# A change to a kernel

A Trainium2 kernel in raw Bass. Each change is traced through the code before it is run; then its result is given, and at the end why.

## The inputs

From the reference program:

~~~python
kernel_name = 'mk_conv_seq_d2_conv_nhwc256_r4_544317'
~~~

The reference program's inputs, by name, type and shape:

~~~text
x: float32 [4, 16, 16, 64]
L0_conv_gn_scale: float32 [64]
L0_conv_gn_bias: float32 [64]
L0_conv_w_qkv: float32 [64, 192]
L0_conv_w_out: float32 [64, 64]
L0_conv_b_out: float32 [64]
L1_conv_gamma: float32 [64]
L1_conv_beta: float32 [64]
L1_conv_Wq: float32 [64, 64]
L1_conv_bq: float32 [64]
L1_conv_Wk: float32 [64, 64]
L1_conv_bk: float32 [64]
L1_conv_Wv: float32 [64, 64]
L1_conv_bv: float32 [64]
L1_conv_Wp: float32 [64, 64]
L1_conv_bp: float32 [64]
~~~

## The kernel

This version passes the check below. Parts that the changes do not touch are left out, as marked.

~~~python
from contextlib import ExitStack
import numpy as np
import concourse.bass as bass
from concourse import mybir
F32 = mybir.dt.float32
F32R = mybir.dt.float32r
ALU = mybir.AluOpType
ACT = mybir.ActivationFunctionType
AX_X = mybir.AxisListType.X
B, N, C = 4, 256, 64
HALF = 128
HEADS = 4
HD = C // HEADS
PAIRS = HEADS // 2
GROUPS = 8
# ... lines 16 to 23 stand in the diff
def _place(*names_and_widths):
    for name, width in names_and_widths:
        _cols[name] = (_width[0], _width[0] + width)
        _width[0] += width
    return _width[0]
BN = 6
# ... lines 30 to 48 stand in the diff
    with ExitStack() as ctx:
        def sb(name, shape, dt=F32):
            return ctx.enter_context(nc.sbuf_tensor(name, shape, dt))
        def sem(name):
            return ctx.enter_context(nc.semaphore(name))
        par = sb("par", [128, WIDTH])
        def P(name):
            a, z = _cols[name]
            return par[:, a:z]
# ... lines 58 to 76 stand in the diff
        share_r = sb("share_r", [C, 128], F32R)
        idle = sb("idle", [128, 128], mybir.dt.bfloat16)
        eye = sb("eye", [128, 128])
        warm = sb("warm", [128, 1])
        half = sb("half", [C, B])
        bn = sb("bn", [C, 2, B, 6])
# ... lines 83 to 85 left out
        rstd = sb("rstd", [C, 2, B])
        sc = sb("sc", [C, 2, B])
# ... lines 88 to 95 stand in the diff
        ot = sb("ot", [128, B, N])
        rden = sb("rden", [128, B, 8])
        rn = sb("rn", [128, B, 8, 32])
        rt = sb("rt", [128, B, N])
        xn1 = sb("xn1", [C, B, N])
        xs1 = sb("xs1", [128, B, N], F32R)
        qs1 = sb("qs1", [128, B, N], F32R)
        kh1, kl1 = sb("kh1", [128, B, N], F32R), sb("kl1", [128, B, N], F32R)
        vn = sb("vn", [128, B, 2, 2, C + 1])
        nmax1 = sb("nmax1", [128, B, 2], F32R)
# ... lines 106 to 113 stand in the diff
        x_in = [sem(f"x_in{i}") for i in range(2)]
        a_in, b_in, c_in = sem("a_in"), sem("b_in"), sem("c_in")
        out_sent = sem("out_sent")
        const_ready = sem("const_ready")
# ... lines 118 to 124 stand in the diff
        var_ready, rstd_ready = sem("var_ready"), sem("rstd_ready")
# ... lines 126 to 133 stand in the diff
        pv_made, y_made = sem("pv_made"), sem("y_made")
        ot_ready, rden_ready, rn_ready, rt_ready = sem("ot_ready"), sem("rden_ready"), sem("rn_ready"), sem("rt_ready")
        xn1_ready, xhi1_ready, xs1_ready = sem("xn1_ready"), sem("xhi1_ready"), sem("xs1_ready")
        xs1_early = sem("xs1_early")
        q1_made, k1_made, vn_made = sem("q1_made"), sem("k1_made"), sem("vn_made")
        q1_hi, k1_hi, vn_ready = sem("q1_hi"), sem("k1_hi"), sem("vn_ready")
        q1_ready, k1_ready = sem("q1_ready"), sem("k1_ready")
        s1_made, s1_max = sem("s1_made"), sem("s1_max")
# ... lines 142 to 159 stand in the diff
            return slice(t * HALF, (t + 1) * HALF)
        def o1_tile(b, *half):
            tiles = 2 - len(half)
            return bank("PV1", b, *half)[:, 0, 0:tiles * (C + 1)].rearrange("p (t c) -> p t c", t=tiles)
        CHAINS = [(0, 0, 1), (0, 1, B)] + [(1, b, b + 1) for b in range(B)]
        CHAINS0 = len(CHAINS) - B
        def chain_of(layer, b):
            return next(i for i, (l, a, z) in enumerate(CHAINS) if l == layer and a <= b < z)
# ... lines 168 to 181 left out
        def _(pool):
# ... lines 183 to 192 left out
            nc.gpsimd.memset(half[:], -0.5).then_inc(const_ready, 1)
            nc.gpsimd.memset(share[:], 1 / 32).then_inc(const_ready, 1)
            nc.gpsimd.memset(v0[:], 1.0).then_inc(const_ready, 1)
# ... lines 196 to 248 stand in the diff
            act.dma_start(par[:, END_A:END_B], params[:, END_A:END_B]).then_inc(b_in, 16)
            act.wait_ge(idle_ready, 1)
# ... lines 251 to 264 stand in the diff
                act.wait_ge(c_in, 16)
                nc.scalar.copy(w1_h[:], wide1()).then_inc(w1_hi, 1)
# ... lines 267 to 274 stand in the diff
                nc.scalar.activation(xs0[0:C, 0, :], xin[:, 0, :], ACT.Identity,
                                     bias=tb[:, 0, 0:1], scale=sc[:, 0, 0:1]).then_inc(xhi_ready, 1)
            def x_norm(b):
                act.wait_ge(x_in[1], 16)
                act.wait_ge(sc_ready, chain_of(0, b) + 1)
                act.wait_ge(tb_ready, chain_of(0, b) + 1)
                nc.scalar.activation(xn0[:, b, :], xin[:, b, :], ACT.Identity,
                                     bias=tb[:, 0, b:b + 1], scale=sc[:, 0, b:b + 1]).then_inc(xn_ready, 1)
# ... lines 283 to 304 stand in the diff
                act.wait_ge(sc_ready, chain_of(1, b) + 1)
                act.wait_ge(tb_ready, chain_of(1, b) + 1)
                nc.scalar.activation(xn1[:, b, :], bank_y[0:C, 0:N], ACT.Identity,
                                     bias=tb[:, 1, b:b + 1], scale=sc[:, 1, b:b + 1]).then_inc(xn1_ready, 1)
            def x_hi1(b):
                act.wait_ge(xn1_ready, b + 1)
# ... lines 311 to 325 stand in the diff
                    nc.scalar.activation(pt1[:, b, :, token_tiles(half[0])], bank("T1", b, *half)[:, 0, :].rearrange("p (t n) -> p t n", t=2),
# ... lines 327 to 341 stand in the diff
            def then(ins):
                ins.then_inc(dve_step, 1)
                steps[0] += 1
                dve.wait_ge(dve_step, steps[0])
            def dve_then(ins):
                ins.then_inc(dve_step, 1)
# ... lines 348 to 369 stand in the diff
                for b in range(a, z):
                    ins = nc.vector.bn_aggr(mv[:, layer, b, :], hop_tile(i)[0:C, b - a].rearrange("p m s -> p (m s)"))
                ins.then_inc(var_ready, 1)
# ... lines 373 to 389 left out
            def x_norm(b):
                dve.wait_ge(tb_ready, 1)
                nc.vector.tensor_scalar(xn0[:, 0, :], xin[:, 0, :], sc[:, 0, 0:1], tb[:, 0, 0:1],
                                        ALU.mult, ALU.add).then_inc(xn_ready, 1)
            def x_lo(b):
                dve.wait_ge(xn_ready, 1)
                dve.wait_ge(xhi_ready, 1)
                nc.vector.tensor_tensor(xs0[C:128, 0, :], xn0[:, 0, :], xs0[0:C, 0, :].bitcast(F32),
# ... lines 398 to 421 stand in the diff
                dve.wait_ge(pv_made, b + 1)
                nc.vector.transpose(ot[:, b, :], bank_o[:, 0:N]).then_inc(ot_ready, 1)
            def out_denominator(b):
                dve.wait_ge(ot_ready, b + 1)
                nc.vector.reciprocal(rden[:, b, :], blocks(b)[:, :, HD]).then_inc(rden_ready, 1)
            def out_divided(b):
                dve.wait_ge(rden_ready, b + 1)
                dve.wait_ge(const_ready, 6)
                nc.vector.tensor_tensor(rn[:, b, :, 0:HD], blocks(b)[:, :, 0:HD],
                                        rden[:, b, :].unsqueeze(2).broadcast_to([128, 8, HD]), ALU.mult).then_inc(rn_ready, 1)
            def out_turned_back(b):
                dve.wait_ge(rn_ready, b + 1)
                nc.vector.transpose(rt[:, b, :], rn[:, b, :, :].rearrange("p k r -> p (k r)")).then_inc(rt_ready, 1)
            def blocks(b):
                return ot[:, b, :].rearrange("p (k r) -> p k r", r=32)
            def x_lo1(b):
                dve.wait_ge(xhi1_ready, b + 1)
                nc.vector.tensor_tensor(xs1[C:128, b, :], xn1[:, b, :], xs1[0:C, b, :].bitcast(F32),
# ... lines 440 to 450 stand in the diff
                if half:
                    nc.vector.tensor_reduce(nmax1[:, b, half[0]:half[0] + 1], bank("S1", b, *half)[:, 0, :], AX_X, ALU.max,
                                            negate=True).then_inc(s1_max, 1)
                else:
                    nc.vector.tensor_reduce(nmax1[:, b, :], bank("S1", b)[:, :, :], AX_X, ALU.max,
                                            negate=True).then_inc(s1_max, 1)
            def final(b, *half):
# ... lines 458 to 461 left out
                for i, t in enumerate(tiles):
                    ins = nc.vector.scalar_tensor_tensor(res[:, b, t, :], o1[:, i, 0:C], rden1[:, b, t:t + 1],
# ... lines 464 to 482 stand in the diff
                layer, a, z = CHAINS[i]
                pe.wait_ge(a_in, 16)
# ... lines 485 to 487 left out
                pe.wait_ge(const_ready, 1)
# ... lines 489 to 497 stand in the diff
                else:
                    pe.wait_ge(xs_ready, b)
            def x_split1(b):
                if b < LO1_POOL:
# ... lines 502 to 560 stand in the diff
                if b >= 1:
# ... lines 562 to 567 left out
            def y_input(b):
# ... lines 569 to 574 left out
                pe.matmul(bank_y[:, 0:N], wvn_h[:, 1:3, :].rearrange("p g c -> p (g c)"), xs0[:, b, :],
# ... lines 576 to 588 stand in the diff
                q_or_k1("Q1", b, 0, q1_made)
# ... lines 590 to 613 stand in the diff
                    mm = pe.matmul(o, q_t, kl1[:, b, :], start=False, stop=True)
# ... lines 615 to 621 stand in the diff
                    o, queries = o[:, 0, :].rearrange("p (t n) -> p t n", t=2), token_tiles(t)
                    pe.matmul(o, nmax1[:, b, t:t + 1].broadcast_to([128, 128]),
# ... lines 624 to 628 left out
                for j in range(2):
                    for part in (kh1, kl1):
                        mm = pe.matmul(o[:, j, :], part[:, b, token_tiles(j)], qs1[:, b, queries],
                                       start=False, stop=(j == 1 and part is kl1), skip_group_check=True)
                mm.then_inc(t1_made, 1)
# ... lines 634 to 640 stand in the diff
                        mm = pe.matmul(o1[:, i, :], pt1[:, b, j, token_tiles(t)], vn[:, b, j, 0, :],
                                       start=(j == 0), stop=(j == 1))
                mm.then_inc(pv1_made, 1)
            def keep_warm(times):
# ... lines 645 to 664 stand in the diff
    import concourse.bacc as bacc
    from concourse.bass_utils import run_bass_kernel_spmd
    params = np.zeros((128, WIDTH), np.float32)
    def put(name, value, rows=slice(0, 128)):
        a, z = _cols[name]
        params[rows, a:z] = value
    def twice(w):
        return np.concatenate([w, w], axis=0)
# ... lines 673 to 677 left out
    put("member", np.repeat(member, BN, axis=1), slice(0, C))
    for i, vec in ((V_SCALE0, L0_conv_gn_scale), (V_BIAS0, L0_conv_gn_bias),
# ... lines 680 to 694 stand in the diff
    put("p1", twice(np.asarray(L1_conv_Wp)))
    put("bp", np.asarray(L1_conv_bp)[None, :])
# ... lines 697 to 699 left out
    ins = [nc.dram_tensor(n, a.shape, mybir.dt.from_np(a.dtype), kind="ExternalInput").ap() for n, a in arrays.items()]
# ... lines 701 to 703 left out
~~~

## The check

Each version is built for the chip and then run in the instruction-level simulator with its race detector on. The run must end, and the outputs must be finite and agree with the reference within bounds. A version can fail by a data race, a semaphore race, a deadlock, NaN or inf, wrong values, a read of memory that it has not written, or a refusal by the build. The simulator fills memory that was never written with NaN and refuses most reads of bytes that still belong to an earlier tile.

## Change 1, to the kernel above

~~~diff
--- before.py
+++ after.py
@@ -16,8 +16,6 @@
 SCALE = float(C) ** -0.5
 EPS0, EPS1 = 1e-5, 1e-3
 HW = 32
-RING = 4
-PROJ = 2
 LO1_POOL = 3
 _cols = {}
 _width = [0]
@@ -30,19 +28,31 @@
 MEMBERS = C // GROUPS
 HOPW = MEMBERS * BN
 END_A = _place(("group", 128), ("vec", 16), ("member", HOPW))
-END_B = _place(("qkv0", 3 * C), ("ksub", 128))
-WIDTH = _place(("qk1", 2 * C), ("eye2", C), ("v1t", 2 * C), ("p1", C), ("bp", C), ("out0", C))
+END_B = _place(("qkv0", 3 * C))
+WIDTH = _place(("qk1", 2 * C), ("eye2", C), ("v1t", 2 * C), ("p1", C), ("bp", C), ("out0", 2 * C))
 V_SCALE0, V_BIAS0, V_SCALE1, V_BIAS1, V_BQ, V_BK, V_BV, V_QMASK = range(8)
 def _tiles(text):
     return tuple((name, *map(int, numbers)) for name, *numbers in (word.split(".") for word in text.split()))
-RING_TILES = _tiles("""
-    S.0.0 S.0.1 S.0.2 S.0.3 T.0.0 T.0.1 T.0.2 T.0.3 S.1.0 S.1.1 S.1.2 T.1.0 T.1.1 S.1.3
-    T.1.2 S.2.0 T.1.3 S.2.1 S.2.2 T.2.0 S.2.3 T.2.1 T.2.2 S.3.0 T.2.3 S.3.1 S.3.2 T.3.0 T.3.1 S.3.3
-    T.3.2 T.3.3 S1.0 S1.1 T1.0 T1.1 S1.2 PV1.0 PV1.1 T1.2 S1.3.0 S1.3.1 PV1.2 T1.3.0 T1.3.1 PV1.3.0
-    PV1.3.1""")
-PROJ_TILES = _tiles("""
-    K.0 Q.0 WV K.1 Q.1 V.0 Q.2 K.2 V.1 Q.3 K.3 V.2 V.3 Q1.0 K1.0 Q1.1 K1.1 VN.0 VN.1 Q1.2 K1.2 VN.2
-    Q1.3 K1.3 VN.3""")
+BANKS = tuple(map(_tiles, (
+    """
+        WV QK.1 S.1.3 T.0.3 S.2.3 T.2.2 T.3.0 T1.0 T1.1 K1.3 PV1.3.0
+    """,
+    """
+        QK.0 V.1 S.1.2 S.1.1 T.1.2 S.3.2 S.3.0 Q1.0 VN.0 Q1.1 PV1.0 T1.2 S1.3.1
+    """,
+    """
+        V.0 S.0.3 QK.3 T.1.1 T.2.3 T.3.1 S1.1 S1.2 PV1.2 PV1.3.1
+    """,
+    """
+        S.0.0 T.0.0 V.2 T.0.2 T.1.3 S.3.3 S.3.1 T.3.2 K1.1 Q1.2 Q1.3 T1.3.0
+    """,
+    """
+        S.0.1 T.0.1 S.1.0 S.2.0 S.2.2 T.2.0 K1.0 VN.1 VN.2 VN.3 T1.3.1
+    """,
+    """
+        S.0.2 QK.2 V.3 S.2.1 T.1.0 T.2.1 T.3.3 S1.0 K1.2 PV1.1 S1.3.0
+    """,
+)))
 def tokens(dram):
     return dram.rearrange("b h w c -> b (h w) c").rearrange("b (p t) c -> p b (t c)", t=2)
 def build(nc, x, params, out):
@@ -58,19 +68,18 @@
         def V(i, rows=C):
             a = _cols["vec"][0] + i
             return par[0:rows, a:a + 1]
-        def wide0(i):
-            return P("qkv0")[:, i * C:(i + 1) * C].rearrange("p (m h d) -> p m h d", m=PAIRS, h=2).unsqueeze(3).broadcast_to(
-                [128, PAIRS, 2, 4, HD])
+        def wide0():
+            return P("qkv0")[:, 0:2 * C].rearrange("p (i h d) -> p i h d", i=2, h=HEADS).unsqueeze(3).broadcast_to(
+                [128, 2, HEADS, 2, HD])
         def wide1():
             return P("qk1").rearrange("p (i c) -> p i c", i=2).unsqueeze(2).broadcast_to([128, 2, 2, C])
         xin = sb("xin", [C, B, N])
-        wqk_h, wqk_l = (sb(n, [128, 2, PAIRS, 2, 4, HD], F32R) for n in ("wqk_h", "wqk_l"))
+        wqk_h, wqk_l = (sb(n, [128, 2, HEADS, 2, HD], F32R) for n in ("wqk_h", "wqk_l"))
         wv0_h, wv0_l = sb("wv0_h", [128, C], F32R), sb("wv0_l", [128, C], F32R)
         w1_h, w1_l = sb("w1_h", [128, 2, 2, C], F32R), sb("w1_l", [128, 2, 2, C], F32R)
         wvn_h = sb("wvn_h", [128, 3, C], F32R)
         wvp_l = sb("wvp_l", [128, C], F32R)
         ident = sb("ident", [128, 128], F32R)
-        ksub = sb("ksub", [128, 128], F32R)
         row = sb("row", [C, C])
         row_s = sb("row_s", [C, C], F32R)
         share = sb("share", [C, 128])
@@ -88,8 +97,8 @@
         tb = sb("tb", [C, 2, B])
         xn0 = sb("xn0", [C, B, N])
         xs0 = sb("xs0", [128, B, N], F32R)
-        qs = sb("qs", [128, B, PAIRS, N], F32R)
-        ks = sb("ks", [128, B, PAIRS, N], F32R)
+        qk = sb("qk", [128, B, 2, N], F32R)
+        kl = sb("kl", [128, B, N], F32R)
         v0 = sb("v0", [128, B, 2, HEADS, HW])
         nmax = sb("nmax", [128, B, HEADS, 2], F32R)
         pt = sb("pt", [128, B, HEADS, 2, N])
@@ -106,8 +115,7 @@
         pt1 = sb("pt1", [128, B, 2, N])
         rden1 = sb("rden1", [128, B, 2])
         res = sb("res", [128, B, 2, C])
-        ring = [ctx.enter_context(nc.psum_tensor(f"ring{i}", [128, 2, N], F32)) for i in range(RING)]
-        proj = [ctx.enter_context(nc.psum_tensor(f"proj{i}", [128, 512], F32)) for i in range(PROJ)]
+        banks = [ctx.enter_context(nc.psum_tensor(f"bank{i}", [128, 2, N], F32)) for i in range(len(BANKS))]
         bank_y = ctx.enter_context(nc.psum_tensor("bank_y", [128, 512], F32))
         bank_o = ctx.enter_context(nc.psum_tensor("bank_o", [128, 512], F32))
         HOP = N
@@ -118,7 +126,7 @@
         spread_zero = sem("spread_zero")
         idle_ready, eye_zero, eye_ready = sem("idle_ready"), sem("eye_zero"), sem("eye_ready")
         split_consts = sem("split_consts")
-        w0_hi, wq_lo, wk_lo, wv_lo = sem("w0_hi"), sem("wq_lo"), sem("wk_lo"), sem("wv_lo")
+        w0_hi, w0_lo, wv_hi, wv_lo = sem("w0_hi"), sem("w0_lo"), sem("wv_hi"), sem("wv_lo")
         w1_hi, w1_lo = sem("w1_hi"), sem("w1_lo")
         wvp_made, wvp_hi, wvp_ready = sem("wvp_made"), sem("wvp_hi"), sem("wvp_ready")
         spread_ready, spread_hop, nmean_ready = sem("spread_ready"), sem("spread_hop"), sem("nmean_ready")
@@ -126,8 +134,8 @@
         sc_ready, tb_ready = sem("sc_ready"), sem("tb_ready")
         xn_ready, xhi_ready = sem("xn_ready"), sem("xhi_ready")
         xs_ready0, xs_ready = sem("xs_ready0"), sem("xs_ready")
-        q_made, k_made, k_less, v_made = sem("q_made"), sem("k_made"), sem("k_less"), sem("v_made")
-        q_hi, k_hi = sem("q_hi"), sem("k_hi")
+        qk_made, v_made = sem("qk_made"), sem("v_made")
+        qk_hi = sem("qk_hi")
         q_ready, k_ready, v_ready = sem("q_ready"), sem("k_ready"), sem("v_ready")
         s_made, s_max = sem("s_made"), sem("s_max")
         t_made, exp_done = sem("t_made"), sem("exp_done")
@@ -142,18 +150,20 @@
         t1_made, exp1_done, pv1_made = sem("t1_made"), sem("exp1_done"), sem("pv1_made")
         res_ready = sem("res_ready")
         dve_step = sem("dve_step")
-        read_by = {"S": s_max, "T": exp_done, "S1": s1_max, "T1": exp1_done,
-                   "WV": wvp_ready, "Q": q_ready, "K": k_ready, "V": v_ready, "Q1": q1_ready,
-                   "K1": k1_ready, "VN": vn_ready, "PV1": res_ready}
+        read_by = {"S": s_max, "T": exp_done, "S1": s1_max, "T1": exp1_done, "WV": wvp_ready, "QK": k_ready,
+                   "V": v_ready, "Q1": q1_ready, "K1": k1_ready, "VN": vn_ready, "PV1": res_ready}
+        def turn_of(b, h):
+            return HEADS * b + (h if b % 2 == 0 else (h + 2) % HEADS) + 1
         def bank(*tile):
-            if tile in RING_TILES:
-                return ring[RING_TILES.index(tile) % RING]
-            return proj[PROJ_TILES.index(tile) % PROJ]
-        def wait_bank(pe, tiles, *tile):
-            before = tiles.index(tile) - (RING if tiles is RING_TILES else PROJ)
-            if before >= 0:
-                name, image, part = (*tiles[before], 0, 0)[:3]
-                pe.wait_ge(read_by[name], (HEADS * image if name in ("S", "T") else image) + part + 1)
+            return next(bank for bank, tiles in zip(banks, BANKS) if tile in tiles)
+        def flat(*tile):
+            return bank(*tile).rearrange("p t n -> p (t n)")
+        def wait_bank(pe, *tile):
+            tiles = next(tiles for tiles in BANKS if tile in tiles)
+            at = tiles.index(tile)
+            if at > 0:
+                name, image, part = (*tiles[at - 1], 0, 0)[:3]
+                pe.wait_ge(read_by[name], turn_of(image, part) if name in ("S", "T") else image + part + 1)
         def nth(b, half=0):
             return b + half + 1
         def token_tiles(t):
@@ -196,53 +206,37 @@
             nc.gpsimd.memset(rn[:, :, :, HD:HD + 1], 1.0).then_inc(const_ready, 1)
             nc.gpsimd.memset(rn[:, :, :, HD + 1:32], 0.0).then_inc(const_ready, 1)
             nc.gpsimd.memset(vn[:], 1.0).then_inc(const_ready, 1)
+            last = []
+            def pool_wait():
+                if last:
+                    pool.wait_ge(*last[-1])
             def inverse_std(i):
                 layer, a, z = CHAINS[i]
                 pool.wait_ge(const_ready, 2)
+                pool_wait()
                 pool.wait_ge(var_ready, i + 1)
                 nc.gpsimd.tensor_tensor(rstd[:, layer, a:z], mv[:, layer, a:z, 1], half[:, a:z],
                                         ALU.pow).then_inc(rstd_ready, 1)
+                last.append((rstd_ready, i + 1))
             def x_lo(b):
+                pool_wait()
                 pool.wait_ge(xhi_ready, b + 1)
                 nc.gpsimd.tensor_tensor(xs0[C:128, b, :], xn0[:, b, :], xs0[0:C, b, :].bitcast(F32),
                                         ALU.subtract).then_inc(xs_ready, 1)
+                last.append((xs_ready, b))
             def x_lo1(b):
+                pool_wait()
                 pool.wait_ge(xhi1_ready, b + 1)
                 nc.gpsimd.tensor_tensor(xs1[C:128, b, :], xn1[:, b, :], xs1[0:C, b, :].bitcast(F32),
                                         ALU.subtract).then_inc(xs1_early, 1)
-            def weights_q_lo():
-                pool.wait_ge(w0_hi, 2)
-                nc.gpsimd.tensor_tensor(wqk_l[:, 0], wide0(0), wqk_h[:, 0].bitcast(F32), ALU.subtract).then_inc(wq_lo, 1)
+                last.append((xs1_early, b + 1))
             def weights1_lo():
+                pool_wait()
                 pool.wait_ge(w1_hi, 1)
                 nc.gpsimd.tensor_tensor(w1_l[:], wide1(), w1_h[:].bitcast(F32), ALU.subtract).then_inc(w1_lo, 1)
-            inverse_std(0)
-            pool.wait_ge(rstd_ready, 1)
-            weights_q_lo()
-            pool.wait_ge(wq_lo, 1)
-            inverse_std(1)
-            pool.wait_ge(rstd_ready, 2)
-            x_lo(1)
-            pool.wait_ge(xs_ready, 1)
-            x_lo(2)
-            pool.wait_ge(xs_ready, 2)
-            x_lo(3)
-            pool.wait_ge(xs_ready, 3)
-            weights1_lo()
-            pool.wait_ge(w1_lo, 1)
-            inverse_std(2)
-            pool.wait_ge(rstd_ready, 3)
-            x_lo1(0)
-            pool.wait_ge(xs1_early, 1)
-            inverse_std(3)
-            pool.wait_ge(rstd_ready, 4)
-            x_lo1(1)
-            pool.wait_ge(xs1_early, 2)
-            inverse_std(4)
-            pool.wait_ge(rstd_ready, 5)
-            x_lo1(2)
-            pool.wait_ge(xs1_early, 3)
-            inverse_std(5)
+                last.append((w1_lo, 1))
+            inverse_std(0); weights1_lo(); inverse_std(1); x_lo(1); x_lo(2); x_lo(3); inverse_std(2); x_lo1(0)
+            inverse_std(3); x_lo1(1); inverse_std(4); x_lo1(2); inverse_std(5)
         @block.scalar
         def _(act):
             act.dma_start(par[:, 0:END_A], params[:, 0:END_A]).then_inc(a_in, 16)
@@ -251,14 +245,13 @@
             nc.scalar.activation(warm[:], idle[:, 0:1], ACT.Exp)
             def weights0_hi():
                 act.wait_ge(b_in, 16)
-                nc.scalar.copy(wqk_h[:, 1], wide0(1)).then_inc(w0_hi, 1)
-                nc.scalar.copy(wqk_h[:, 0], wide0(0)).then_inc(w0_hi, 1)
-                nc.scalar.copy(wv0_h[:], P("qkv0")[:, 2 * C:3 * C]).then_inc(w0_hi, 1)
+                nc.scalar.copy(wqk_h[:], wide0()).then_inc(w0_hi, 1)
+            def weights_v_hi():
+                act.wait_ge(b_in, 16)
+                nc.scalar.copy(wv0_h[:], P("qkv0")[:, 2 * C:3 * C]).then_inc(wv_hi, 1)
             def constants():
                 act.wait_ge(eye_ready, 1)
-                act.wait_ge(b_in, 16)
                 nc.scalar.copy(ident[:], eye[:]).then_inc(split_consts, 1)
-                nc.scalar.copy(ksub[:], P("ksub")).then_inc(split_consts, 1)
                 act.wait_ge(const_ready, 3)
                 nc.scalar.copy(share_r[:], share[:]).then_inc(split_consts, 1)
             def weights1_hi():
@@ -267,8 +260,8 @@
                 nc.scalar.copy(wvn_h[:, 1:3, :], P("eye2").unsqueeze(1).broadcast_to([128, 2, C])).then_inc(w1_hi, 1)
             def weights_vp_hi():
                 act.wait_ge(wvp_made, 1)
-                nc.scalar.copy(wvn_h[:, 0, :], bank("WV")[:, 0:C]).then_inc(wvp_hi, 1)
-            def x_norm_hi():
+                nc.scalar.copy(wvn_h[:, 0, :], flat("WV")[:, 0:C]).then_inc(wvp_hi, 1)
+            def x_norm_hi(b=0):
                 act.wait_ge(x_in[0], 16)
                 act.wait_ge(sc_ready, 1)
                 act.wait_ge(tb_ready, 1)
@@ -283,22 +276,16 @@
             def x_hi(b):
                 act.wait_ge(xn_ready, b + 1)
                 nc.scalar.copy(xs0[0:C, b, :], xn0[:, b, :]).then_inc(xhi_ready, 1)
-            def q_hi_part(b):
-                act.wait_ge(q_made, b + 1)
-                nc.scalar.copy(qs[:, b, :, :], bank("Q", b)[:, :].rearrange("p (m n) -> p m n", m=PAIRS)).then_inc(q_hi, 1)
-            def k_hi_part(b):
-                act.wait_ge(k_made, b + 1)
-                nc.scalar.copy(ks[:, b, :, :], bank("K", b)[:, :].rearrange("p (m n) -> p m n", m=PAIRS)).then_inc(k_hi, 1)
-            def k_all(b):
-                act.wait_ge(k_less, b + 1)
-                nc.scalar.copy(ks[:, b, :, :], bank("K", b)[:, :].rearrange("p (m n) -> p m n", m=PAIRS)).then_inc(k_ready, 1)
+            def qk_hi_part(b):
+                act.wait_ge(qk_made, b + 1)
+                nc.scalar.copy(qk[:, b, :, :], bank("QK", b)[:, :, :]).then_inc(qk_hi, 1)
             def v_copy(b):
                 act.wait_ge(const_ready, 4)
                 act.wait_ge(v_made, b + 1)
                 nc.scalar.copy(v0[:, b, :, :, 0:HD],
-                               bank("V", b)[:, 0:2 * C].rearrange("p (t h d) -> p t h d", t=2, h=HEADS)).then_inc(v_ready, 1)
+                               flat("V", b)[:, 0:2 * C].rearrange("p (t h d) -> p t h d", t=2, h=HEADS)).then_inc(v_ready, 1)
             def exp(b, h):
-                act.wait_ge(t_made, HEADS * b + h + 1)
+                act.wait_ge(t_made, turn_of(b, h))
                 nc.scalar.activation(pt[:, b, h, :, :], bank("T", b, h)[:, :, :], ACT.Exp,
                                      scale=SCALE).then_inc(exp_done, 1)
             def x_norm1(b):
@@ -311,15 +298,15 @@
                 nc.scalar.copy(xs1[0:C, b, :], xn1[:, b, :]).then_inc(xhi1_ready, 1)
             def q_hi1_part(b):
                 act.wait_ge(q1_made, b + 1)
-                nc.scalar.activation(qs1[0:C, b, :], bank("Q1", b)[0:C, 0:N], ACT.Identity, bias=V(V_BQ)).then_inc(q1_hi, 1)
+                nc.scalar.activation(qs1[0:C, b, :], flat("Q1", b)[0:C, 0:N], ACT.Identity, bias=V(V_BQ)).then_inc(q1_hi, 1)
             def k_hi1_part(b):
                 act.wait_ge(k1_made, b + 1)
-                nc.scalar.activation(kh1[:, b, :], bank("K1", b)[:, 0:N], ACT.Identity, bias=V(V_BK, 128)).then_inc(k1_hi, 1)
+                nc.scalar.activation(kh1[:, b, :], flat("K1", b)[:, 0:N], ACT.Identity, bias=V(V_BK, 128)).then_inc(k1_hi, 1)
             def vn_copy(b):
                 act.wait_ge(vn_made, b + 1)
                 act.wait_ge(const_ready, 7)
                 nc.scalar.copy(vn[:, b, :, :, 0:C],
-                               bank("VN", b)[:, 0:N].rearrange("p (t g c) -> p t g c", t=2, g=2)).then_inc(vn_ready, 1)
+                               flat("VN", b)[:, 0:N].rearrange("p (t g c) -> p t g c", t=2, g=2)).then_inc(vn_ready, 1)
             def exp1(b, *half):
                 act.wait_ge(t1_made, nth(b, *half))
                 if half:
@@ -327,15 +314,14 @@
                                          ACT.Exp, scale=SCALE).then_inc(exp1_done, 1)
                 else:
                     nc.scalar.activation(pt1[:, b, :, :], bank("T1", b)[:, :, :], ACT.Exp, scale=SCALE).then_inc(exp1_done, 1)
-            weights0_hi(); constants(); x_norm_hi(); weights1_hi(); k_hi_part(0); x_norm(1)
-            q_hi_part(0); x_hi(1); k_all(0); weights_vp_hi(); x_norm(2); x_norm(3); k_hi_part(1); x_hi(2); q_hi_part(1)
-            exp(0, 0); k_all(1); exp(0, 1); exp(0, 2); v_copy(0); exp(0, 3); q_hi_part(2); k_hi_part(2)
-            x_hi(3); k_all(2); exp(1, 0); exp(1, 1); exp(1, 2); exp(1, 3); v_copy(1); q_hi_part(3); exp(2, 0)
-            k_hi_part(3); x_norm1(0); k_all(3); exp(2, 1); exp(2, 2); x_hi1(0); exp(2, 3); v_copy(2)
-            v_copy(3); exp(3, 0); x_norm1(1); q_hi1_part(0); x_hi1(1); k_hi1_part(0); exp(3, 1); exp(3, 2)
-            exp(3, 3); q_hi1_part(1); k_hi1_part(1); x_norm1(2); vn_copy(0); x_hi1(2); vn_copy(1)
-            k_hi1_part(2); q_hi1_part(2); exp1(0); exp1(1); x_norm1(3); x_hi1(3); vn_copy(2); q_hi1_part(3)
-            k_hi1_part(3); exp1(2); vn_copy(3); exp1(3, 0); exp1(3, 1)
+            constants(); weights0_hi(); weights_v_hi(); weights1_hi(); x_norm_hi(0); weights_vp_hi()
+            qk_hi_part(0); v_copy(0); x_norm(1); x_hi(1); x_norm(2); x_hi(2); x_norm(3); x_hi(3)
+            qk_hi_part(1); v_copy(1); qk_hi_part(2); exp(0, 0); exp(0, 1); qk_hi_part(3); v_copy(2); v_copy(3)
+            exp(0, 2); exp(0, 3); exp(1, 2); exp(1, 3); exp(1, 0); exp(1, 1); x_norm1(0); x_hi1(0); exp(2, 0)
+            exp(2, 1); exp(2, 2); exp(2, 3); q_hi1_part(0); exp(3, 2); exp(3, 3); x_norm1(1); x_hi1(1)
+            k_hi1_part(0); vn_copy(0); exp(3, 0); exp(3, 1); k_hi1_part(1); q_hi1_part(1); x_norm1(2)
+            x_hi1(2); exp1(0); vn_copy(1); k_hi1_part(2); q_hi1_part(2); exp1(1); vn_copy(2); x_norm1(3)
+            x_hi1(3); exp1(2); q_hi1_part(3); k_hi1_part(3); vn_copy(3); exp1(3, 0); exp1(3, 1)
         @block.vector
         def _(dve):
             steps = [0]
@@ -348,22 +334,22 @@
                 steps[0] += 1
             def dve_wait():
                 dve.wait_ge(dve_step, steps[0])
-            def group_spread(i):
+            def stats(b):
+                dve.wait_ge(x_in[min(b, 1)], 16)
+                dve_then(nc.vector.bn_stats(bn[:, 0, b, :], xin[:, b, :]))
+            def stats1(b):
+                dve.wait_ge(y_made, b + 1)
+                dve_then(nc.vector.bn_stats(bn[:, 1, b, :], bank_y[0:C, 0:N]))
+                spread_out(chain_of(1, b))
+            def spread_out(i):
                 layer, a, z = CHAINS[i]
-                for b in range(a, z):
-                    ins = nc.vector.bn_stats(bn[:, layer, b, :], xin[:, b, :] if layer == 0 else bank_y[0:C, 0:N])
-                then(ins)
+                dve_wait()
+                dve.wait_ge(a_in, 16)
                 dve.wait_ge(const_ready, 1)
                 nc.vector.tensor_tensor(spread[0:C, layer, a:z], P("member")[0:C, :].rearrange("p (m s) -> p m s", m=MEMBERS).unsqueeze(1).broadcast_to(
                                         [C, z - a, MEMBERS, BN]),
                                         bn[:, layer, a:z, :].unsqueeze(2).broadcast_to([C, z - a, MEMBERS, BN]),
                                         ALU.mult).then_inc(spread_ready, 1)
-            def stats(i):
-                dve.wait_ge(x_in[i], 16)
-                group_spread(i)
-            def stats1(b):
-                dve.wait_ge(y_made, b + 1)
-                group_spread(chain_of(1, b))
             def group_var(i):
                 layer, a, z = CHAINS[i]
                 dve.wait_ge(spread_hop, i + 1)
@@ -398,24 +384,27 @@
                                         ALU.subtract).then_inc(xs_ready0, 1)
             def weights0_lo():
                 dve.wait_ge(w0_hi, 1)
-                nc.vector.tensor_tensor(wqk_l[:, 1], wide0(1), wqk_h[:, 1].bitcast(F32), ALU.subtract).then_inc(wk_lo, 1)
+                nc.vector.tensor_tensor(wqk_l[:], wide0(), wqk_h[:].bitcast(F32), ALU.subtract).then_inc(w0_lo, 1)
             def weights_v_lo():
-                dve.wait_ge(w0_hi, 3)
+                dve.wait_ge(wv_hi, 1)
                 nc.vector.tensor_tensor(wv0_l[:], P("qkv0")[:, 2 * C:3 * C], wv0_h[:].bitcast(F32), ALU.subtract).then_inc(wv_lo, 1)
             def weights_vp_lo():
                 dve.wait_ge(wvp_hi, 1)
-                nc.vector.tensor_tensor(wvp_l[:], bank("WV")[:, 0:C], wvn_h[:, 0, :].bitcast(F32), ALU.subtract)
-                then(nc.vector.tensor_tensor(row[:], bank("WV")[0:C, 128:128 + C], P("bp")[0:C, :], ALU.add))
+                nc.vector.tensor_tensor(wvp_l[:], flat("WV")[:, 0:C], wvn_h[:, 0, :].bitcast(F32), ALU.subtract)
+                then(nc.vector.tensor_tensor(row[:], flat("WV")[0:C, 128:128 + C], P("bp")[0:C, :], ALU.add))
                 then(nc.vector.tensor_copy(row_s[:], row[:]))
                 nc.vector.scalar_tensor_tensor(row_s[:], row_s[:].bitcast(F32), V(V_QMASK), row[:],
                                                ALU.mult, ALU.add).then_inc(wvp_ready, 1)
             def q_lo(b):
-                dve.wait_ge(q_hi, b + 1)
-                nc.vector.scalar_tensor_tensor(qs[:, b, :, :], qs[:, b, :, :].bitcast(F32), V(V_QMASK, 128),
-                                               bank("Q", b)[:, :].rearrange("p (m n) -> p m n", m=PAIRS),
-                                               ALU.mult, ALU.add).then_inc(q_ready, 1)
+                dve.wait_ge(qk_hi, b + 1)
+                nc.vector.scalar_tensor_tensor(qk[:, b, 0, :], qk[:, b, 0, :].bitcast(F32), V(V_QMASK, 128),
+                                               bank("QK", b)[:, 0, :], ALU.mult, ALU.add).then_inc(q_ready, 1)
+            def k_lo(b):
+                dve.wait_ge(qk_hi, b + 1)
+                nc.vector.tensor_tensor(kl[:, b, :], bank("QK", b)[:, 1, :], qk[:, b, 1, :].bitcast(F32),
+                                        ALU.subtract).then_inc(k_ready, 1)
             def smax(b, h):
-                dve.wait_ge(s_made, HEADS * b + h + 1)
+                dve.wait_ge(s_made, turn_of(b, h))
                 nc.vector.tensor_reduce(nmax[:, b, h, :], bank("S", b, h)[:, :, :], AX_X, ALU.max,
                                         negate=True).then_inc(s_max, 1)
             def out_turned(b):
@@ -440,11 +429,11 @@
                                         ALU.subtract).then_inc(xs1_ready, 1)
             def q_lo1(b):
                 dve.wait_ge(q1_hi, b + 1)
-                nc.vector.scalar_tensor_tensor(qs1[C:128, b, :], bank("Q1", b)[0:C, 0:N], V(V_BQ),
+                nc.vector.scalar_tensor_tensor(qs1[C:128, b, :], flat("Q1", b)[0:C, 0:N], V(V_BQ),
                                                qs1[0:C, b, :].bitcast(F32), ALU.add, ALU.subtract).then_inc(q1_ready, 1)
             def k_lo1(b):
                 dve.wait_ge(k1_hi, b + 1)
-                nc.vector.scalar_tensor_tensor(kl1[:, b, :], bank("K1", b)[:, 0:N], V(V_BK, 128), kh1[:, b, :].bitcast(F32),
+                nc.vector.scalar_tensor_tensor(kl1[:, b, :], flat("K1", b)[:, 0:N], V(V_BK, 128), kh1[:, b, :].bitcast(F32),
                                                ALU.add, ALU.subtract).then_inc(k1_ready, 1)
             def smax1(b, *half):
                 dve.wait_ge(s1_made, nth(b, *half))
@@ -464,19 +453,18 @@
                                                          vn[:, b, t, 1, 0:C], ALU.mult, ALU.add)
                 ins.then_inc(res_ready, 1)
             dve.wait_ge(a_in, 16)
-            stats(0); group_var(0); weights0_lo(); scale_shift(0); x_norm(0); stats(1); x_lo(0); group_var(1)
-            scale_shift(1)
-            q_lo(0); smax(0, 0); weights_vp_lo(); smax(0, 1); smax(0, 2); smax(0, 3); q_lo(1); weights_v_lo(); smax(1, 0)
-            smax(1, 1); smax(1, 2); q_lo(2); out_turned(0); out_denominator(0); out_divided(0)
-            out_turned_back(0); smax(1, 3); smax(2, 0); stats1(0); smax(2, 1); smax(2, 2)
-            group_var(2); q_lo(3); scale_shift(2); smax(2, 3); out_turned(1); out_denominator(1)
-            out_divided(1); out_turned_back(1); smax(3, 0); stats1(1); smax(3, 1); smax(3, 2)
-            group_var(3); out_turned(2); out_denominator(2); scale_shift(3); out_divided(2)
-            out_turned_back(2); smax(3, 3); q_lo1(0); stats1(2); k_lo1(0); group_var(4)
-            q_lo1(1); k_lo1(1); scale_shift(4); out_turned(3); out_denominator(3); out_divided(3)
-            out_turned_back(3); smax1(0); stats1(3); smax1(1); q_lo1(2); group_var(5)
-            k_lo1(2); scale_shift(5); smax1(2); x_lo1(3); final(0); final(1); q_lo1(3); k_lo1(3); smax1(3, 0)
-            smax1(3, 1); final(2); final(3, 0); final(3, 1)
+            stats(0); spread_out(0); group_var(0); stats(1); stats(2); scale_shift(0); stats(3); x_norm(0)
+            spread_out(1); weights0_lo(); x_lo(0); weights_v_lo(); group_var(1); weights_vp_lo(); q_lo(0)
+            scale_shift(1); k_lo(0); smax(0, 0); smax(0, 1); smax(0, 2); q_lo(1); k_lo(1); smax(0, 3); q_lo(2)
+            smax(1, 2); smax(1, 3); k_lo(2); smax(1, 0); smax(1, 1); q_lo(3); smax(2, 0); smax(2, 1); k_lo(3)
+            out_turned(0); out_denominator(0); out_divided(0); out_turned_back(0); smax(2, 2); stats1(0)
+            smax(2, 3); group_var(2); smax(3, 2); scale_shift(2); smax(3, 3); out_turned(1)
+            out_denominator(1); out_divided(1); out_turned_back(1); smax(3, 0); smax(3, 1); stats1(1)
+            group_var(3); q_lo1(0); scale_shift(3); out_turned(2); out_denominator(2); out_divided(2)
+            out_turned_back(2); k_lo1(0); stats1(2); smax1(0); group_var(4); q_lo1(1); out_turned(3)
+            scale_shift(4); k_lo1(1); out_denominator(3); out_divided(3); out_turned_back(3); smax1(1)
+            stats1(3); k_lo1(2); final(0); group_var(5); q_lo1(2); scale_shift(5); smax1(2); x_lo1(3)
+            final(1); q_lo1(3); k_lo1(3); final(2); smax1(3, 0); smax1(3, 1); final(3, 0); final(3, 1)
         @block.tensor
         def _(pe):
             def hop(i):
@@ -489,9 +477,9 @@
                 pe.matmul(hop_tile(i), P("group"), spread[:, layer, a:z], start=True, stop=True).then_inc(spread_hop, 1)
             def weights_vp():
                 pe.wait_ge(c_in, 16)
-                wait_bank(pe, PROJ_TILES, "WV")
-                pe.matmul(bank("WV")[:, 0:C], P("v1t")[0:C, :], P("p1")[0:C, :], start=True, stop=True)
-                pe.matmul(bank("WV")[0:C, 128:128 + C], V(V_BV).broadcast_to([C, C]), P("p1")[0:C, :], start=True, stop=True).then_inc(wvp_made, 1)
+                wait_bank(pe, "WV")
+                pe.matmul(flat("WV")[:, 0:C], P("v1t")[0:C, :], P("p1")[0:C, :], start=True, stop=True)
+                pe.matmul(flat("WV")[0:C, 128:128 + C], V(V_BV).broadcast_to([C, C]), P("p1")[0:C, :], start=True, stop=True).then_inc(wvp_made, 1)
             def x_split(b):
                 if b == 0:
                     pe.wait_ge(xs_ready0, 1)
@@ -502,59 +490,74 @@
                     pe.wait_ge(xs1_early, b + 1)
                 else:
                     pe.wait_ge(xs1_ready, b - LO1_POOL + 1)
-            def q_or_k(kind, b, i, low, made):
-                pe.wait_ge(low, 1)
+            def qk_(b):
+                pe.wait_ge(w0_lo, 1)
                 x_split(b)
-                wait_bank(pe, PROJ_TILES, kind, b)
-                for p in range(PAIRS):
-                    o = bank(kind, b)[:, p * N:(p + 1) * N]
-                    pe.matmul(o, wqk_h[:, i, p].rearrange("p h r d -> p (h r d)"), xs0[:, b, :], start=(p == 0), stop=False, skip_group_check=True)
-                    mm = pe.matmul(o, wqk_l[:, i, p].rearrange("p h r d -> p (h r d)"), xs0[:, b, :], start=False, stop=True, skip_group_check=True)
-                mm.then_inc(made, 1)
-            def q(b):
-                q_or_k("Q", b, 0, wq_lo, q_made)
-            def k(b):
-                q_or_k("K", b, 1, wk_lo, k_made)
-            def k_minus_hi(b):
-                pe.wait_ge(k_hi, b + 1)
-                pe.wait_ge(split_consts, 2)
-                pe.matmul(bank("K", b)[:, :], ksub[:, :], ks[:, b, :, :].rearrange("p m n -> p (m n)"),
-                          start=False, stop=True, skip_group_check=True).then_inc(k_less, 1)
+                wait_bank(pe, "QK", b)
+                for i in range(2):
+                    for w in (wqk_h, wqk_l):
+                        mm = pe.matmul(bank("QK", b)[:, i, :], w[:, i].rearrange("p h r d -> p (h r d)"), xs0[:, b, :],
+                                       start=(i == 0 and w is wqk_h), stop=(i == 1 and w is wqk_l), skip_group_check=True)
+                mm.then_inc(qk_made, 1)
             def v(b):
                 pe.wait_ge(wv_lo, 1)
                 x_split(b)
-                wait_bank(pe, PROJ_TILES, "V", b)
+                wait_bank(pe, "V", b)
                 for t in range(2):
-                    o = bank("V", b)[:, t * C:(t + 1) * C]
+                    o = flat("V", b)[:, t * C:(t + 1) * C]
                     x_t = xs0[:, b, t * HALF:(t + 1) * HALF]
                     pe.matmul(o, x_t, wv0_h[:, :], start=True, stop=False)
                     mm = pe.matmul(o, x_t, wv0_l[:, :], start=False, stop=True)
                 mm.then_inc(v_made, 1)
             def rows(h):
-                return slice(64 * (h % 2), 64 * (h % 2) + 64)
-            def scores(b, h):
+                return slice(HW * h, HW * (h + 1))
+            def heads(j):
+                return 2 * j, 2 * j + 1
+            def scores_wait(b, j):
                 pe.wait_ge(q_ready, b + 1)
                 pe.wait_ge(k_ready, b + 1)
-                wait_bank(pe, RING_TILES, "S", b, h)
+                for h in heads(j):
+                    wait_bank(pe, "S", b, h)
+            def scores_step(b, h, t, low):
+                mm = pe.matmul(bank("S", b, h)[:, t, :], qk[rows(h), b, 0, t * HALF:(t + 1) * HALF],
+                               kl[rows(h), b, :] if low else qk[rows(h), b, 1, :], start=(t == 0 and not low),
+                               stop=(t == 1 and low), skip_group_check=True)
+                if t == 1 and low:
+                    mm.then_inc(s_made, 1)
+            def scores(b, j):
+                scores_wait(b, j)
                 for t in range(2):
-                    mm = pe.matmul(bank("S", b, h)[:, t, :], qs[rows(h), b, h // 2, t * HALF:(t + 1) * HALF],
-                                   ks[rows(h), b, h // 2, :], start=True, stop=True)
-                mm.then_inc(s_made, 1)
+                    for low in (False, True):
+                        for h in heads(j):
+                            scores_step(b, h, t, low)
             def minus_max(o, nm):
                 for t in range(2):
                     pe.matmul(o[:, :, t * HALF:(t + 1) * HALF], nm[:, t:t + 1].broadcast_to([128, 128]),
                               ident[:, :].unsqueeze(1).broadcast_to([128, 2, 128]),
                               start=(t == 0), stop=False, skip_group_check=True)
-            def scores_t(b, h):
-                pe.wait_ge(s_max, HEADS * b + h + 1)
-                wait_bank(pe, RING_TILES, "T", b, h)
+            def maxima(b, j):
                 pe.wait_ge(split_consts, 1)
-                o = bank("T", b, h)
-                minus_max(o, nmax[:, b, h, :])
+                for h in heads(j):
+                    pe.wait_ge(s_max, turn_of(b, h))
+                    wait_bank(pe, "T", b, h)
+                    minus_max(bank("T", b, h), nmax[:, b, h, :])
+            def scores_t_step(b, h, t, low):
+                mm = pe.matmul(bank("T", b, h)[:, t, :], (kl[rows(h), b] if low else qk[rows(h), b, 1])[:, t * HALF:(t + 1) * HALF],
+                               qk[rows(h), b, 0, :], start=False, stop=(t == 1 and low), skip_group_check=True)
+                if t == 1 and low:
+                    mm.then_inc(t_made, 1)
+            def scores_t(b, j):
                 for t in range(2):
-                    mm = pe.matmul(o[:, t, :], ks[rows(h), b, h // 2, t * HALF:(t + 1) * HALF],
-                                   qs[rows(h), b, h // 2, :], start=False, stop=(t == 1), skip_group_check=True)
-                mm.then_inc(t_made, 1)
+                    for low in (False, True):
+                        for h in heads(j):
+                            scores_t_step(b, h, t, low)
+            def scores_both(b, j, b2, j2):
+                scores_wait(b2, j2)
+                for t in range(2):
+                    for low in (False, True):
+                        for h, h2 in zip(heads(j), heads(j2)):
+                            scores_t_step(b, h, t, low)
+                            scores_step(b2, h2, t, low)
             def pv(b):
                 pe.wait_ge(v_ready, b + 1)
                 pe.wait_ge(exp_done, HEADS * (b + 1))
@@ -576,13 +579,13 @@
                           start=True, stop=False, skip_group_check=True)
             def y(b):
                 pe.wait_ge(rt_ready, b + 1)
-                pe.matmul(bank_y[0:C, 0:N], P("out0"), rt[:, b, :], start=False, stop=True,
+                pe.matmul(bank_y[:, 0:N], P("out0"), rt[:, b, :], start=False, stop=True,
                           skip_group_check=True).then_inc(y_made, 1)
             def q_or_k1(kind, b, i, made):
                 pe.wait_ge(w1_lo, 1)
                 x_split1(b)
-                wait_bank(pe, PROJ_TILES, kind, b)
-                o = bank(kind, b)[:, 0:N]
+                wait_bank(pe, kind, b)
+                o = flat(kind, b)[:, 0:N]
                 pe.matmul(o, w1_h[:, i].rearrange("p r c -> p (r c)"), xs1[:, b, :], start=True, stop=False)
                 pe.matmul(o, w1_l[:, i].rearrange("p r c -> p (r c)"), xs1[:, b, :], start=False, stop=True).then_inc(made, 1)
             def q1(b):
@@ -590,24 +593,24 @@
             def k1(b):
                 q_or_k1("K1", b, 1, k1_made)
             def vn1(b):
-                pe.wait_ge(split_consts, 3)
+                pe.wait_ge(split_consts, 2)
                 pe.wait_ge(wvp_ready, 1)
                 x_split1(b)
-                wait_bank(pe, PROJ_TILES, "VN", b)
+                wait_bank(pe, "VN", b)
                 for t in range(2):
                     x_t = xs1[:, b, t * HALF:(t + 1) * HALF]
-                    o = bank("VN", b)[:, t * 2 * C:(t + 1) * 2 * C]
+                    o = flat("VN", b)[:, t * 2 * C:(t + 1) * 2 * C]
                     pe.matmul(o, x_t, wvn_h[:, 0:2, :].rearrange("p g c -> p (g c)"), start=(t == 0), stop=False,
                               skip_group_check=True)
                     pe.matmul(o[:, 0:C], x_t, wvp_l[:, :], start=False, stop=False, skip_group_check=True)
-                mm = pe.matmul(bank("VN", b)[:, 0:N].rearrange("p (t g c) -> p t g c", t=2, g=2)[:, :, 1, :], share_r[:, :],
+                mm = pe.matmul(flat("VN", b)[:, 0:N].rearrange("p (t g c) -> p t g c", t=2, g=2)[:, :, 1, :], share_r[:, :],
                                row_s[:, :].unsqueeze(1).broadcast_to([C, 2, C]), start=False, stop=True,
                                skip_group_check=True)
                 mm.then_inc(vn_made, 1)
             def scores1(b, *half):
                 pe.wait_ge(q1_ready, b + 1)
                 pe.wait_ge(k1_ready, b + 1)
-                wait_bank(pe, RING_TILES, "S1", b, *half)
+                wait_bank(pe, "S1", b, *half)
                 for i, t in enumerate(half or (0, 1)):
                     o, q_t = bank("S1", b, *half)[:, i, :], qs1[:, b, t * HALF:(t + 1) * HALF]
                     pe.matmul(o, q_t, kh1[:, b, :], start=True, stop=False)
@@ -615,7 +618,7 @@
                 mm.then_inc(s1_made, 1)
             def scores1_t(b, *half):
                 pe.wait_ge(s1_max, nth(b, *half))
-                wait_bank(pe, RING_TILES, "T1", b, *half)
+                wait_bank(pe, "T1", b, *half)
                 o = bank("T1", b, *half)
                 if half:
                     t = half[0]
@@ -634,7 +637,7 @@
             def pv1(b, *half):
                 pe.wait_ge(vn_ready, b + 1)
                 pe.wait_ge(exp1_done, nth(b, *half))
-                wait_bank(pe, RING_TILES, "PV1", b, *half)
+                wait_bank(pe, "PV1", b, *half)
                 o1 = o1_tile(b, *half)
                 for i, t in enumerate(half or (0, 1)):
                     for j in range(2):
@@ -645,20 +648,16 @@
                 for _ in range(times):
                     pe.matmul(bank_o[:, 0:128], idle[:, :], idle[:, :], start=True, stop=True)
             pe.wait_ge(idle_ready, 1)
-            keep_warm(20); hop(0); keep_warm(16); hop(1); k(0); keep_warm(4); q(0); k_minus_hi(0); y_input(0)
-            keep_warm(14)
-            scores(0, 0); scores(0, 1); weights_vp(); k(1); scores(0, 2); scores(0, 3); q(1); scores_t(0, 0); k_minus_hi(1)
-            scores_t(0, 1); scores_t(0, 2); scores_t(0, 3); scores(1, 0); v(0); scores(1, 1); q(2)
-            scores(1, 2); k(2); pv(0); k_minus_hi(2); scores_t(1, 0); scores_t(1, 1); scores(1, 3)
-            scores_t(1, 2); scores(2, 0); y(0); scores_t(1, 3); scores(2, 1); scores(2, 2); v(1);
-            q(3); scores_t(2, 0); hop(2); scores(2, 3); k(3); pv(1); k_minus_hi(3); scores_t(2, 1)
-            scores_t(2, 2); y_input(1); scores(3, 0); scores_t(2, 3); y(1); v(2); scores(3, 1); scores(3, 2)
-            pv(2); hop(3); v(3); scores_t(3, 0); scores_t(3, 1); scores(3, 3); q1(0)
-            k1(0); y_input(2); y(2); scores_t(3, 2); scores_t(3, 3); q1(1); k1(1)
-            hop(4); pv(3); vn1(0); scores1(0); vn1(1); y_input(3); y(3); scores1(1); q1(2); k1(2)
-            scores1_t(0); hop(5); scores1_t(1); vn1(2); scores1(2); pv1(0); pv1(1)
-            q1(3); k1(3); scores1_t(2); vn1(3); scores1(3, 0); scores1(3, 1); pv1(2); scores1_t(3, 0)
-            scores1_t(3, 1); pv1(3, 0); pv1(3, 1)
+            keep_warm(26); hop(0); keep_warm(15); weights_vp(); keep_warm(7); hop(1); keep_warm(8); qk_(0)
+            v(0); y_input(0); keep_warm(33); scores(0, 0); keep_warm(5); scores(0, 1); keep_warm(3); qk_(1)
+            v(1); maxima(0, 0); qk_(2); scores_t(0, 0); scores(1, 1); qk_(3); v(2); scores(1, 0); maxima(0, 1)
+            v(3); scores_t(0, 1); scores(2, 0); maxima(1, 1); pv(0); scores_t(1, 1); scores(2, 1)
+            maxima(1, 0); y(0); scores_both(1, 0, 3, 1); hop(2); maxima(2, 0); pv(1); maxima(2, 1); y_input(1)
+            scores_both(2, 1, 3, 0); scores_t(2, 0); y(1); q1(0); k1(0); maxima(3, 1); hop(3); scores_t(3, 1)
+            pv(2); maxima(3, 0); vn1(0); y_input(2); scores_t(3, 0); y(2); k1(1); scores1(0); q1(1); hop(4)
+            pv(3); vn1(1); scores1_t(0); scores1(1); y_input(3); y(3); k1(2); pv1(0); hop(5); q1(2)
+            scores1_t(1); vn1(2); scores1(2); pv1(1); scores1_t(2); q1(3); k1(3); vn1(3); pv1(2)
+            scores1(3, 0); scores1(3, 1); scores1_t(3, 0); scores1_t(3, 1); pv1(3, 0); pv1(3, 1)
 def kernel(x, L0_conv_gn_scale, L0_conv_gn_bias, L0_conv_w_qkv, L0_conv_w_out, L0_conv_b_out,
            L1_conv_gamma, L1_conv_beta, L1_conv_Wq, L1_conv_bq, L1_conv_Wk, L1_conv_bk,
            L1_conv_Wv, L1_conv_bv, L1_conv_Wp, L1_conv_bp):
@@ -680,15 +679,13 @@
                    (V_SCALE1, L1_conv_gamma), (V_BIAS1, L1_conv_beta), (V_BQ, L1_conv_bq),
                    (V_BK, L1_conv_bk), (V_BV, L1_conv_bv)):
         params[:, _cols["vec"][0] + i] = twice(np.asarray(vec))
-    part = np.arange(128) % 64 // HD
-    params[:, _cols["vec"][0] + V_QMASK] = np.where(part >= 2, -1.0, 0.0)
-    put("ksub", np.diag(np.where(part % 2 == 1, -1.0, 0.0)))
+    params[:, _cols["vec"][0] + V_QMASK] = np.where(np.arange(128) % HW >= HD, -1.0, 0.0)
     qkv = np.asarray(L0_conv_w_qkv).reshape(C, HEADS, 3, HD)
     put("qkv0", twice(qkv.transpose(0, 2, 1, 3).reshape(C, 3 * C)))
     w_out = np.zeros((HEADS, 32, C), np.float32)
     w_out[:, 0:HD, :] = np.asarray(L0_conv_w_out).reshape(HEADS, HD, C)
     w_out[0, HD, :] = np.asarray(L0_conv_b_out)
-    put("out0", w_out.reshape(128, C))
+    put("out0", np.tile(w_out.reshape(128, C), (1, 2)))
     put("qk1", twice(np.concatenate([np.asarray(L1_conv_Wq), np.asarray(L1_conv_Wk)], axis=1)))
     put("eye2", twice(np.eye(C)))
     put("v1t", np.tile(np.asarray(L1_conv_Wv).T, (2, 2)))
~~~

### Trace

1. The diff, hunk by hunk.
 - Constants: `RING` and `PROJ` go, and `BANKS` lists the tiles of six PSUM banks. `ksub` leaves the parameters; `out0` widens to 2*C.
 - Buffers: `qs`/`ks` become `qk` and `kl`; `ksub` goes; six `bank{i}` replace four ring and two proj tensors.
 - Semaphores: `w0_lo`, `wv_hi`, `qk_made`, `qk_hi` replace the q/k ones; `turn_of` is new, and `wait_bank` uses it.
 - Pool queue: `pool_wait` with `last`; new order.
 - Scalar queue: `weights0_hi` split, `qk_hi_part`, `exp` waits on `turn_of`; new order.
 - Vector queue: `stats` split from `spread_out`, `q_lo`, `k_lo`, `smax` by `turn_of`; new order.
 - Tensor queue: `qk_`, `scores` by head pairs, `maxima`, `scores_t`, `scores_both`, `y` over 128 rows; new order.
 - Host: `V_QMASK` by `HW`, tiled `out0`.

2. PSUM space. Each `bank{i}` is [128, 2, 256] fp32, 2 KiB per partition. Six plus `bank_y` and `bank_o` make eight, which is all there is. SBUF loses `ksub` and half of `qs`/`ks`; no growth of note.

3. Weight shape. `wide0()` reads 2*C = 128 columns as (i 2, h 4, d 16), broadcast to [128, 2, 4, 2, 16], matching `wqk_h`. Each `w[:, i]` flattens to 128 columns, so head h owns rows 32h to 32h+31, the first 16 and a copy. `V_QMASK` is -1 where row%32 >= 16, so `q_lo` leaves q_hi above and q − q_hi below in each head. The K side uses `qk[..,1,:]` in both halves, then `kl`. The sum is (q_hi + q_lo)(k_hi + k_lo). Consistent.

4. `q_lo` reads and writes `qk[:, b, 0, :]` and PSUM `[:, 0, :]`, one PSUM tensor input. `k_lo` has one PSUM input too. Legal, as the Trainium skill on PSUM allows one tensor input from PSUM per VectorE instruction. Does `k_ready` as the `QK` reader also cover `q_lo`'s read? The vector order puts `q_lo(b)` before `k_lo(b)` for all b: q_lo(0) k_lo(0), q_lo(1) k_lo(1), q_lo(2)…k_lo(2), q_lo(3)…k_lo(3). Covered by the strict FIFO.

5. Row tiles. `scores_step` for heads 2j, 2j+1 uses 32-row tiles and different banks: S.0.0 in bank 3, S.0.1 in bank 4; S.0.2 bank 5, S.0.3 bank 2. In `scores_both(1,0,3,1)`: T.1.0 bank 5, S.3.2 bank 1, T.1.1 bank 2, S.3.3 bank 3. In `scores_both(2,1,3,0)`: T.2.2 bank 0, S.3.0 bank 1, T.2.3 bank 2, S.3.1 bank 3. All distinct, so the row-tile rule for one bank is respected there.

6. Accumulation flags. In `scores_step` only t=0, high sets `start`; t=1 columns then find clear bits and overwrite. `maxima` starts T with t=0 only, and the T steps accumulate. `qk_` is the same. Fine.

7. `turn_of(b, h)`. For b=0: h 0,1,2,3 give 1,2,3,4. For b=1: h=2→5, 3→6, 0→7, 1→8. For b=2: 0→9, 1→10, 2→11, 3→12. For b=3: 2→13, 3→14, 0→15, 1→16. The increments must come in that order for both `s_made` and `t_made`.

8. `s_made` on the tensor queue: scores(0,0) 1,2; scores(0,1) 3,4; scores(1,1) heads 2,3 → 5,6; scores(1,0) → 7,8; scores(2,0) → 9,10; scores(2,1) → 11,12; `scores_both(1, 0, 3, 1)` S heads 2,3 of image 3 → 13,14; `scores_both(2, 1, 3, 0)` → 15,16. It agrees, and the `smax` calls follow the same sequence.

9. `t_made`. scores_t(0,0) → 1,2; scores_t(0,1) → 3,4; scores_t(1,1) heads 2,3 → 5,6; `scores_both(1, 0, ...)` heads 0,1 → 7,8. Next in the text: `scores_both(2, 1, 3, 0); scores_t(2, 0)`. The signature is `scores_both(b, j, b2, j2)`, so b=2, j=1: T heads 2,3 of image 2 increment to 9 and 10. Only then does `scores_t(2, 0)` bring heads 0,1 to 11 and 12. `turn_of` says 9,10 for heads 0,1 and 11,12 for heads 2,3. The orders disagree for image 2.

10. Does another wait cover `exp(2, 0)`? It has one wait, `act.wait_ge(t_made, turn_of(b, h))` = 9, then reads `bank("T", 2, 0)`, bank 4. Value 9 arrives when the last matmul of T.2.2 in bank 0 completes. The four matmuls of T.2.0, `scores_t_step(2, 0, t, low)`, stand later on the tensor queue, and their increment is the 11th. The scalar calls before it, `x_norm1(0); x_hi1(0)`, need `sc_ready`/`tb_ready` of image 0 of layer 1, produced after hop(2), which is before `scores_both(2, 1, ...)`. Nothing orders the read after those writes. `exp(2, 1)`, waiting for 10, has the same gap against T.2.1 in bank 5. `exp(2, 2)` and `exp(2, 3)` are merely late.

11. Does a deadlock stop the run earlier? Tensor waits: scores(0,1) needs v_ready 1 (V.0 in bank 2), set by v_copy(0) behind qk_hi_part(0). qk_(1) needs WV's `wvp_ready`, behind hop(1). scores(1,0) needs S.1.2's s_max 5 and exp_done 2. maxima(0,1) needs v_ready 3 and s_max 6. scores(2,0) needs s_max 7 and V.3's v_ready 4. maxima(1,0) needs QK.3's k_ready 4; k_lo(3) stands behind smax(2,1), already issuable. `scores_both(2,1,3,0)` needs s_max 13,14, behind group_var(2), whose hop(2) stands earlier; stats1(0) needs y(0), also earlier. No cycle up to the racing point on the printed lines.

12. Pool: each `pool_wait` waits on the previous instruction's own semaphore; `(xs_ready, b)` gives 1,2,3 for x_lo(1..3). Closed.

13. Weighing. Addresses, flags and early bank turnover hold. The fault at `t_made` stands on every schedule: ScalarE reads T.2.0 when 9 is reached, while TensorE writes the same bank with no ordering. The Trainium skill on PSUM calls same-bank access by two engines a collision. Incomplete scores would also feed the softmax, but the race detector should report the unordered accesses first. Both increments come from one in-order queue, so it is less a semaphore race than a data race in PSUM. Forecast: a data race at `exp(2, 0)` against `scores_t(2, 0)`.

Verdict before the run: it fails with a data race (chance of passing: 4 in 100).

### Result

The version failed with a data race.

~~~text
PsumBankConflict: PSUM bank conflict (core 0): Activation READ(bank4) and the earlier PE WRITE(bank4) both use PSUM bank 4, partitions 0-31, and nothing orders them: the earlier instruction is PE instruction #288 and engine Activation is only synchronized with PE instructions through #278.
Prior Instruction I-918 :  PE Matmult out=[dt.float32@bank4_set+256:[[512, 128], [1, 256]]] in=[dt.float32r@qk_set+1024:[[2048, 32], [1, 256]], dt.float32r@kl_set+640:[[1024, 32], [1, 128]]] start_tensor_calc=False stop_tensor_calc=True tile_size=(32, 128) tile_position=(0, 0)  update:S[t_made]++1
Current Instruction I-209 : ACT Activation wait:S[t_made]>=9 out=[dt.float32@pt_set+4096:[[8192, 128], [1, 512]]] in=[dt.float32@bank4_set:[[512, 128], [1, 512]], 0, 0.125, 0] func=ActivationFunctionType.Exp  update:S[exp_done]++1
~~~

## Trying a fix

Steps 9 and 10 found this fault: I-209 is `exp(2, 0)` waiting for `t_made` 9 on bank 4, and I-918, a K-low matmul on rows 0 to 31, belongs to `scores_t(2, 0)`. Moving that call first matches `turn_of` and keeps the paired row tiles.

~~~diff
--- before.py
+++ after.py
@@ -654,5 +654,5 @@
             v(3); scores_t(0, 1); scores(2, 0); maxima(1, 1); pv(0); scores_t(1, 1); scores(2, 1)
             maxima(1, 0); y(0); scores_both(1, 0, 3, 1); hop(2); maxima(2, 0); pv(1); maxima(2, 1); y_input(1)
-            scores_both(2, 1, 3, 0); scores_t(2, 0); y(1); q1(0); k1(0); maxima(3, 1); hop(3); scores_t(3, 1)
+            scores_t(2, 0); scores_both(2, 1, 3, 0); y(1); q1(0); k1(0); maxima(3, 1); hop(3); scores_t(3, 1)
             pv(2); maxima(3, 0); vn1(0); y_input(2); scores_t(3, 0); y(2); k1(1); scores1(0); q1(1); hop(4)
             pv(3); vn1(1); scores1_t(0); scores1(1); y_input(3); y(3); k1(2); pv1(0); hop(5); q1(2)
~~~

Heads 0 and 1 of image 2 now raise `t_made` to 9 and 10, heads 2 and 3 to 11 and 12, as every `exp` wait assumes. `maxima(2, 0)` already stands before the moved call, so no new wait arises. S.3.0 and S.3.1 still wait for `s_max` 13 and 14, which do not depend on `t_made` 9. The remaining risk is a later fault that the race hid, perhaps on a left-out line; a pass is likely. Chance of passing: 87 in 100.

The patched version passed the check.

The run confirms the reordered line: the data race is gone, the run ends, and no second fault shows. It says nothing of a chip, on which the patched version was not run. The patch cures the fault and adds no wait. `scores_both(2, 1, 3, 0)` still interleaves the same tiles, so no part of the change is given up; only the queue order differs. The printed calls for images 0, 1 and 3 already agree with `turn_of`, so no other place needs mending.

## Why change 1 failed

The rule that decides is in the code: a count on `t_made` says how many tiles are finished, not which. `turn_of` fixes the count at which each tile's reader may start, so the tensor queue must have finished each T tile by the time `t_made` reaches its turn.

Before the change `exp` waited for `HEADS * b + h + 1`, and the tensor queue called `scores_t(b, h)` with h rising within each image, so each wait covered the matmuls of its own tile.

A chip would be exposed too (not run): the Trainium skill on PSUM says a TensorE write and a ScalarE read of one bank and quadrant at once raise `PSUM_COLLISION` and mostly return wrong data; besides, the scores could be read unfinished.

The trace in hindsight. The forecast was right, by the true cause. Step 9 decided it by setting the increments of image 2 against `turn_of`, and step 10 named the pair of accesses that the run reported. Step 2 is false where it says "half of `qs`/`ks`" goes: the two held 8 KiB each per partition, while `qk` holds 8 and `kl` 4, so a quarter goes (4 of 16 KiB). The verdict did not rest on it.

Recounted, steps 5, 7, 8 and 11 hold for the banks and wait values they list. The failing run stopped at the race and so said nothing about deadlock or values after it; the patched version ran to its end with values within bounds. The `exp(2, 1)` gap named in step 10 is closed in the patched version: T.2.1 raises `t_made` to 10.

To carry over. When a counting semaphore is waited on by a computed turn number and the producer's calls are reordered, list the increments in the producer's issue order, including those inside a fused call such as `scores_both`, and check that the tile each waiter reads is finished by the count it waits for; a tile finished before its turn only makes its reader late, as step 10 says of `exp(2, 2)` and `exp(2, 3)`, so long as the producer waits for nothing from that reader before it reaches the count.
